# Cross-attention and gated feed-forward block with 4-bit grouped weights

A Trainium2 kernel in raw Bass, and a series of changes to it. Each change is traced through the code, then its result is given.

Setup and the first chunk turn 4-bit weights into F16 high and low halves in `WGU` and `WD`, in 35 units: the Vector engine extracts integers, the Tensor engine forms difference and scale in a pair of PSUM banks chosen by parity, and the Scalar, Vector and Pool engines scale, multiply and split the result. The token loop runs 8 chunks of 256 tokens through projections, attention, layer norm and the feed-forward layer, whose work for one chunk is spread over slices of the next. Products are formed from high and low halves in three passes that accumulate in F32. Every engine runs its own program, and counting semaphores alone order loads, banks and buffers between them.

## The inputs

The reference program's inputs, by name, type and shape:

~~~text
x: float32 [32, 64, 512]
ctx_4096: float32 [32, 64, 512]
L0_xattn_Wq: float32 [512, 512]
L0_xattn_bq: float32 [512]
L0_xattn_Wk: float32 [512, 512]
L0_xattn_bk: float32 [512]
L0_xattn_Wv: float32 [512, 512]
L0_xattn_bv: float32 [512]
L0_xattn_interference: float32 [16, 4, 4]
L0_xattn_amp: float32 [1]
L0_xattn_Wo: float32 [512, 512]
L0_xattn_bo: float32 [512]
L0_ffn_qweight_gu: uint32 [64, 2752]
L0_ffn_qzeros_gu: uint32 [4, 344]
L0_ffn_scales_gu: float32 [4, 2752]
L0_ffn_g_idx_gu: int32 [512]
L0_ffn_qweight_down: uint32 [172, 512]
L0_ffn_qzeros_down: uint32 [10, 64]
L0_ffn_scales_down: float32 [10, 512]
L0_ffn_g_idx_down: int32 [1376]
~~~

## The kernel

This version passes the check below. Parts that the changes do not touch are left out, as marked.

~~~python
import math
from contextlib import ExitStack
import concourse.bass as bass
from concourse import mybir
P = 128
F32 = mybir.dt.float32
F16 = mybir.dt.float16
BF16 = mybir.dt.bfloat16
I32 = mybir.dt.int32
U32 = mybir.dt.uint32
ALU = mybir.AluOpType
ACT = mybir.ActivationFunctionType
AX_X = mybir.AxisListType.X
ABSMAX = bass.bass_isa.ReduceOp.absmax
BATCH, SEQ, DM = 32, 64, 512
HEADS, SUP, DK = 16, 4, 8
INTER, GROUPS_GU, GROUPS_D = 1376, 4, 10
EPS = 1e-5
KB = DM // P
TOK = 256
TILES = TOK // P
NCHUNK = BATCH * SEQ // TOK
NB = TOK // SEQ
SLOTS = NB * HEADS // 4
FB = (INTER + P - 1) // P
UNITS = (FB + 1) // 2
VROW = 36
VCOLS = 2 * DK + 1
PAIR = 2 * KB * 2 * VCOLS
LN_SCALE = 64.0
P_SCALE = 4096.0
TOP = 14
PASSES = ((0, 0), (0, 1), (1, 0))
T_ORDER = ["x2T0", "x2T1", "cT0", "cT1", "xT0", "xT1", "oT0", "oT1"]
T_LAST = [n for n in T_ORDER if n[0] not in "cx" or n[:2] == "x2"]
T_USES = len(T_ORDER)
T_BEFORE = 2
EXTRAS = ((("cT0",), ("cT1",)), ((), ()), (("xT0",), ("xT1",)), (("oT0",), ()))
FFN_UNITS = 12 * 2 * FB + 2 * 2 * 3 * FB
PRE, EACH, TAIL = (24, 24), (24, 6, 18, 24), (12, 16, 14, 18)
BUDGET = list(PRE) + list(EACH) * NB + list(TAIL)
SLICES = len(BUDGET)
ENDS = [sum(BUDGET[:k + 1]) for k in range(SLICES)]
assert ENDS[-1] == FFN_UNITS
IN_BATCH = [[len(PRE) + len(EACH) * b + j for j in range(len(EACH))] for b in range(NB)]
AT_TAIL = [len(PRE) + len(EACH) * NB + j for j in range(len(TAIL))]
WORDER = (1, 2, 0, 3)
GU_COLS = [(h * INTER + c0, n) for h in range(2) for c0, n in ((0, 512), (512, 512), (1024, INTER - 1024))]
PIECES = [[(kb, False, c0, n) for c0, n in GU_COLS[3 * h:3 * h + 3]] for kb in range(KB) for h in range(2)]
PIECES += [[(fb, True, 0, DM) for fb in range(f0, min(f0 + 2, FB))] for f0 in range(0, FB, 2)]
DQ_UNITS = [(i, unit) for i, piece in enumerate(PIECES) for unit in piece]
ND = len(DQ_UNITS)
PARTS = 3
TICKS = ND + 5
PLACES = ["scales", "w0", "w1", "keys", "values"]
TICKS_AT = {"scales": 6, "w0": 6, "w1": 8, "keys": 10, "values": 10}
assert sum(TICKS_AT.values()) == TICKS
def ticks(place):
    before = sum(TICKS_AT[p] for p in PLACES[:PLACES.index(place)])
    return range(before, before + TICKS_AT[place])
def width(block):
    return min(P, INTER - P * block)
def reached(engine, semaphore, value):
    if isinstance(value, int) and value <= 0:
        return
    engine.wait_ge(semaphore, value)
def build(nc, x, ctx_in, Wq, bq, Wk, bk, Wv, bv, interference, amp, Wo, bo,
          qw_gu, qz_gu, sc_gu, gi_gu, qw_d, qz_d, sc_d, gi_d, out):
    with ExitStack() as stack:
        def sb(name, shape, dt):
            return stack.enter_context(nc.sbuf_tensor(name, shape, dt))
        def sem(name):
            return stack.enter_context(nc.semaphore(name))
        WT = sb("WT", [P, 4, 2, KB, DM], F16)
        WGU = sb("WGU", [P, 2, KB, 2 * INTER], F16)
        WD = sb("WD", [P, 2, FB, DM], F16)
# ... lines 77 to 95 left out
        def carve(nbytes, dt, start=None):
            a = at[0] if start is None else start
            if start is None:
                at[0] += nbytes
            assert a % 4 == 0 and nbytes % 4 == 0 and a + nbytes <= arena_bytes, (a, nbytes)
            v = arena[:, a // 4:(a + nbytes) // 4]
            return v if dt == F32 else v.bitcast(dt)
# ... lines 103 to 124 left out
        def carver(start):
            pos = [start]
            def take(nbytes, dt):
                pos[0] += nbytes
                return carve(nbytes, dt, pos[0] - nbytes)
            return take, pos
# ... lines 131 to 145 left out
        PIECE = INTER * 4
# ... lines 147 to 156 left out
        def words(base, start, n):
            assert start + n <= base.shape[1]
            return base[:, start:start + n]
# ... lines 160 to 163 left out
        def temp(n):
            o[0] += n
            return words(WGU_f, o[0] - n, n)
        SCW, ZW = 2 * INTER * GROUPS_GU // P, 2 * INTER // 64
# ... lines 168 to 172 left out
        bank = [stack.enter_context(nc.psum_tensor(f"bank{i}", [P, 512], F32)) for i in range(8)]
        AB, JB, GB, UB = bank[0:4], bank[4:6], bank[6], bank[7]
        MX = maxima[:, 0, 0:11]
        MR = maxima[:, 1, 0:11]
        BD = small[:, 20:31]
        PW = small[:, 31:42]
        SC = small[:, 42:53]
        IV = small[:, 53:64]
        KQ, KK, KV, KSM, KWO, KTANH, KH, KY = (small[:, 64 + i:65 + i] for i in range(8))
        T1, T2, T3, T4 = (small[:, 72 + i:73 + i] for i in range(4))
        MASK = small[:, 76:80]
        AMP = small[:, 80:81]
        NHALF = small[:, 82:83]
        BQR = small[:, 84:92]
        MXC = small[:, 92:92 + NCHUNK]
        KMASK = small[:, 104:108]
        BMASK = small[:, 108:124].rearrange("p (w v k) -> p w v k", w=2, v=2)
        MXQ, MRQ, BDQ, SCQ = (small[:, 124 + 2 * i:126 + 2 * i] for i in range(4))
        GM = small[:, 100:101]
        KEY = small[:, 101:102]
        LIFT = small[:, 102:103]
        S = {n: sem(n) for n in (
            *(f"w_loaded{w}" for w in range(4)), *(f"ctxm_loaded{c}" for c in range(NCHUNK)),
            "const_loaded", "bo_loaded", "sc_loaded", "gi_loaded", "gid_loaded", "z_loaded", "qw_loaded0", "qw_loaded1",
            "pool_const", "pool_iv", "pool_setup", "dve_setup", "gm_ready", "ident16_ready", "vv_zeroed", "sc_zeroed",
            "t_ready", "wmax_done", "wo_permuted", "fold_done", "fold_evicted", "bias_done", "bias_evicted",
            "max_ready", "max_all", "scale_ready", "whi_done", "wlo_done",
            "scw_loaded", "zw_loaded", "wide_ready", "zwide_ready", "sc_table", "z_table", "maxq_ready", "maxq_all", "scq_ready",
            "sc_high", "sc_rest", "hot_ready", "hotd_ready", "zd_ready",
            "d_int", "d_conv0", "d_conv1", "d_gathered", "d_scaled", "d_w", "d_hi", "d_lo",
            "x_loaded", "ctx_loaded", "v_stacked", "y_stored0", "y_stored1",
            "tr_done", "proj_done", "s_done", "pv_done", "wo_done", "g_done", "u_done", "d_done",
            "t_hi", "t_lo", "qk_evicted", "qm_ready", "v_evicted", "v_hi", "v_lo",
            "jrow_ready", "sel_ready", "max_done", "nm_turned", "nm_ready",
            "st_done", "exp_done", "p_hi", "p_lo", "o_step", "o_ready",
            "xres_ready", "x2_part", "lnx_step", "lny_step", "lnx_var", "lny_var", "lnx_rstd", "lny_rstd",
            "xln_ready", "x2ln_ready",
            "tanh_done", "g_freed", "h_ready", "h_hi", "h_lo", "y_ready")}
        tile_rows = lambda a: a.rearrange("b s n -> (b s) n").rearrange("(c t p) n -> c p t n", p=P, t=TILES)
        x_d, c_d, y_d = tile_rows(x), tile_rows(ctx_in), tile_rows(out)
        def ap(base, part, nparts, off, dims):
            a = base[part:part + nparts]
            return bass.AP(a.tensor, a.offset + off, [list(a.ap[0])] + [list(d) for d in dims])
        is_last = lambda c: isinstance(c, int) and c == NCHUNK - 1
        def t_index(c, name):
            if isinstance(c, int) and c < 0:
                return int(name[-1])
            return (T_LAST if is_last(c) else T_ORDER).index(name)
        def t_at(c, name):
            if isinstance(c, int) and c < 0:
                return int(name[-1]) + (1 if name[0] == "c" else 3)
            if isinstance(c, int) and c == NCHUNK:
                return T_BEFORE + (NCHUNK - 1) * T_USES + len(T_LAST) + int(name[-1]) + 1
            return c * T_USES + (T_BEFORE + t_index(c, name) + 1)
        def v_dmas(e, c, first):
            e.wait_ge(S["v_lo"], 2 * c + 2)
            if first:
                e.wait_ge(S["vv_zeroed"], 1)
            row = HEADS * VROW
            for bb in range(2):
                for q in range(2):
                    e.dma_start(ap(vv, 64 * q, 64, (2 * bb + q) * row, [(4 * row, 2), (1, row)]),
                                ap(vsb, 64 * bb, 64, q * row, [(2 * row, 2), (1, row)])).then_inc(S["v_stacked"], 16)
        def sync_chunk(e, c, first=False):
            if first:
                load_ctx(e, 1)
# ... lines 239 to 250 left out
        def load_ctx(e, n):
            e.wait_ge(S["tr_done"], t_at(n - 2, "cT1"))
            e.dma_start(cin, c_d[n]).then_inc(S["ctx_loaded"], 16)
        def store(e, f):
            for t in range(TILES):
                e.wait_ge(S["y_ready"], 2 * f + t + 3)
                e.dma_start(y_d[f, :, t, :], yout[:, t, :]).then_inc(S[f"y_stored{t}"], 16)
# ... lines 258 to 293 left out
        def load_w(e, w):
            e.dma_start(wraw[w], (Wq, Wk, Wv, Wo)[w].rearrange("(g p) n -> p g n", p=P)).then_inc(S[f"w_loaded{w}"], 16)
        def load_ctx_max(e, c):
            e.dma_start(cmax_st[:, c].rearrange("p (t n) -> p t n", t=TILES), c_d[c]).then_inc(S[f"ctxm_loaded{c}"], 16)
        def load_next_piece(e, i):
            e.wait_ge(S["d_int"], units_before(i - 1))
            load_piece(e, i)
        is_gu = lambda i: i < 2 * KB
# ... lines 302 to 315 left out
        def units_before(i):
            return sum(len(piece) for piece in PIECES[:i])
# ... lines 318 to 344 left out
            e.wait_ge(S["fold_evicted"], 4)
            for t in range(TILES):
                pe_transpose_tile(e, -1, f"cT{t}", cin, S["ctx_loaded"], 16)
            pe_ticks(e, "scales")
            pe_ticks(e, "w0")
            pe_ticks(e, "w1")
        def pe_ticks(e, place):
            for n in ticks(place):
                pe_dequant(e, n - 2)
        def dq_banks(n):
            return (JB[0], JB[1]) if n % 2 == 0 else (GB, UB)
        def pe_dequant(e, n):
            if not 0 <= n < ND:
                return
            _, (blk, down, c0, cols) = DQ_UNITS[n]
            m = width(blk) if down else P
            hot, z, sc3, groups = (hot_d, z_d, sc3_d, GROUPS_D) if down else (hot_gu, z_gu, sc3_gu, GROUPS_GU)
            pick = slice(blk * P, blk * P + m)
            diff, scale = dq_banks(n)
            if n == 0:
                e.wait_ge(S["hot_ready"], 1)
                e.wait_ge(S["sc_table"], 16 * PARTS * GROUPS_GU)
                e.wait_ge(S["z_table"], 16 * GROUPS_GU)
                e.wait_ge(S["ident16_ready"], 1)
            if down and blk == 0:
                e.wait_ge(S["hotd_ready"], 1)
                e.wait_ge(S["zd_ready"], 1)
                e.wait_ge(S["sc_high"], 3)
            reached(e, S["d_w"], n - 1)
            e.matmul(scale[0:m, 0:cols], hot[0:64 + groups, pick], sc3[0:64 + groups, c0:c0 + cols], start=True, stop=True)
            e.matmul(diff[0:m, 0:cols], hot[0:groups, pick], z[0:groups, c0:c0 + cols], start=True, stop=False)
            e.wait_ge(S[f"d_conv{n % 2}"], n // 2 + 1)
            e.matmul(diff[0:m, 0:cols], ident16[0:m, 0:m], wbf[n % 2][0:m, 0:cols], start=False, stop=True).then_inc(S["d_gathered"], 1)
        def t_bank(c, name):
            if isinstance(c, int) and c < 0:
                return {"cT0": AB[2], "cT1": AB[3], "xT0": AB[0], "xT1": AB[1]}[name]
            return {"x2T0": GB, "x2T1": UB}.get(name, JB[1])
        def pe_transpose_tile(e, c, name, src, ready, count):
            tb = t_bank(c, name)
            e.wait_ge(ready, count)
            t = int(name[-1])
            for kb in range(KB):
                mm = e.transpose(tb[:, kb * P:(kb + 1) * P], src[:, t, kb * P:(kb + 1) * P], ident[:, :])
            mm.then_inc(S["tr_done"], 1)
        def pe_extras(e, c, names):
            for name in names:
                if name not in (T_LAST if is_last(c) else T_ORDER):
                    continue
                e.wait_ge(S["t_lo"], t_at(c, name) - 1)
                if name[0] == "o":
                    pe_o_transpose(e, c, 0)
                else:
                    src, ready, count = (cin, S["ctx_loaded"], 16 * (c + 2)) if name[0] == "c" else (
                        xln, S["xln_ready"], 2 * (c + 1) + int(name[-1]) + 1)
                    pe_transpose_tile(e, c, name, src, ready, count)
        def pe_project(e, w, G, jb, src):
            for g2 in range(2):
                g = 2 * G + g2
                n = 0
                for kb in range(KB):
                    for sp, mp in PASSES:
                        mm = e.matmul(jb[:, g2 * TOK:(g2 + 1) * TOK], WT[:, w, sp, kb, g * P:(g + 1) * P],
                                      src[:, mp, kb, :], start=(n == 0), stop=(n == 11))
                        n += 1
            mm.then_inc(S["proj_done"], 1)
        def pe_rows(e, w, t, jb, src, done):
            n = 0
            for kb in range(KB):
                for sp, mp in PASSES:
                    mm = e.matmul(jb[:, :], src[:, sp, kb, t * P:(t + 1) * P], WT[:, w, mp, kb, :],
                                  start=(n == 0), stop=(n == 11))
                    n += 1
            mm.then_inc(done, 1)
# ... lines 418 to 449 left out
        def pe_keep_busy(e, k):
            units = 8 if any(k == slot[3] for slot in IN_BATCH) else BUDGET[k]
            for n in range(units):
                if n % 2 == 0:
                    e.matmul((GB, UB)[n % 4 // 2][:, :], WT[:, 0, 0, 0, 0:P], WT[:, 1, 0, 0, :], start=True, stop=True)
        def pe_chunk(e, c, first=False, last=False):
            f = None if first else c - 1
            ffn = iter(()) if first else pe_ffn(e, f)
            spent = [0]
            def ffn_slice(k):
                if first:
                    pe_keep_busy(e, k)
                    return
                while spent[0] < ENDS[k] - 1e-6:
                    cost = next(ffn, None)
                    if cost is None:
                        break
                    spent[0] += cost
# ... lines 468 to 472 left out
            if first:
# ... lines 474 to 482 left out
                e.wait_ge(S["t_lo"], t_at(-1, "xT1"))
                e.wait_ge(S["d_w"], ND)
            else:
                e.wait_ge(S["y_ready"], 2 * c)
# ... lines 487 to 524 left out
        def pe_scores(e, c, b):
# ... lines 526 to 530 left out
            for i in range(KB):
                for n, (qp, kp) in enumerate(PASSES):
                    for a in range(4):
                        rows = slice(32 * a, 32 * a + 32)
                        mm = e.matmul(AB[a][:, i * P:(i + 1) * P],
                                      qm[rows, qp, NB * i + b, :, :].rearrange("p v t -> p (v t)"),
                                      km[rows, kp, NB * i + b, :, :].rearrange("p v t -> p (v t)"),
                                      start=(n == 0), stop=(n == 2))
                        if i == KB - 1 and n == 2:
                            mm.then_inc(S["s_done"], 1)
        def pe_turn_max(e, c, b):
            e.wait_ge(S["max_done"], SLOTS * c + 4 * b + 4)
            e.transpose(AB[0][:, 0:P], nmf[:, :, :].rearrange("p a n -> p (a n)"), ident[:, :]).then_inc(S["nm_turned"], 1)
        def pe_scores_turned(e, c, b):
            e.wait_ge(S["nm_ready"], NB * c + b + 1)
            for i in range(KB):
                for n, (qp, kp) in enumerate(PASSES):
                    for a in range(4):
                        rows = slice(32 * a, 32 * a + 32)
                        e.matmul(AB[a][:, i * P:(i + 1) * P],
                                 km[rows, kp, NB * i + b, :, :].rearrange("p v t -> p (v t)"),
                                 qm[rows, qp, NB * i + b, :, :].rearrange("p v t -> p (v t)"),
                                 start=(i == 0 and n == 0), stop=False)
            for i in range(KB):
                for a in range(4):
                    rows = slice(32 * a, 32 * a + 32)
                    mm = e.matmul(AB[a][:, i * P:(i + 1) * P], sel[rows, i, :], nmT[rows, :], start=False, stop=(i == KB - 1))
                    if i == KB - 1:
                        mm.then_inc(S["st_done"], 1)
        def pe_values(e, c, p):
            if p == 0:
                e.wait_ge(S["v_stacked"], 64 * (c + 1))
                e.wait_ge(S["qk_evicted"], 4 * c + 3)
            else:
                e.wait_ge(S["o_ready"], SLOTS // 2 * c + p)
            for s in (2 * p, 2 * p + 1):
                b, a = s // 4, s % 4
                e.wait_ge(S["p_lo"], SLOTS * c + s + 1)
                for i in range(KB):
                    at = (KB * (s % 2) + i) * 2 * VCOLS
                    for n, (part, v0) in enumerate(((0, 0), (1, 0), (0, VROW // 2))):
                        mm = e.matmul(JB[0][:, at:at + 2 * VCOLS], phl[:, a, part, i * P:(i + 1) * P],
                                      vv[:, b, :, 4 * i + a, v0:v0 + VCOLS], start=(n == 0), stop=(n == 2))
            mm.then_inc(S["pv_done"], 2)
        def pe_o_transpose(e, c, pair):
            tb = t_bank(c, f"oT{pair}")
            e.wait_ge(S["o_ready"], SLOTS // 2 * c + 4 * pair + 4)
            e.wait_ge(S["t_lo"], t_at(c, f"oT{pair}") - 1)
            for b2 in range(2):
                for hh in range(2):
                    k = 2 * b2 + hh
                    mm = e.transpose(tb[:, k * P:(k + 1) * P], obuf[:, 2 * pair + b2, hh * P:(hh + 1) * P], ident[:, :])
            mm.then_inc(S["tr_done"], 1)
# ... lines 584 to 595 left out
        def act_hi(e, c, name):
            e.wait_ge(S["tr_done"], t_at(c, name))
            src, dst, scale = halves(c, name)
            if name.startswith("oT"):
                for b2 in range(2):
                    ins = e.activation(dst[b2][0], src[b2], ACT.Copy)
            else:
                ins = e.activation(dst[0], src, ACT.Copy, scale=scale)
            ins.then_inc(S["t_hi"], 1)
        def dve_lo(e, c, name):
            e.wait_ge(S["t_hi"], t_at(c, name))
            src, dst, scale = halves(c, name)
            if name.startswith("oT"):
                for b2 in range(2):
                    ins = e.scalar_tensor_tensor(dst[b2][1], src[b2], scale, dst[b2][0], ALU.mult, ALU.subtract)
            else:
                ins = e.scalar_tensor_tensor(dst[1], src, scale, dst[0], ALU.mult, ALU.subtract)
            ins.then_inc(S["t_lo"], 1)
        def ffn_slots():
            g, u, spent = [], [], 0
            for n in range(UNITS):
                k = 12 * min(2, FB - 2 * n)
                g.append(spent + k)
                u.append(spent + 2 * k)
                spent += 2 * k
            d = [spent + 6 * FB, spent + 12 * FB]
            where = lambda x: min(k for k in range(SLICES) if ENDS[k] > x - 1e-6)
            return [where(v) for v in g], [where(v) for v in u], [where(v) for v in d]
        G_AT, U_AT, D_AT = ffn_slots()
        def act_setup(e):
            e.wait_ge(S["bias_done"], 1)
            e.activation(bv_row[:, :], bank[5][:, :], ACT.Copy)
            e.activation(bqk[:, :, :].rearrange("p a b -> p (a b)"), bank[4][:, 0:8], ACT.Copy).then_inc(S["bias_evicted"], 1)
            for i, w in enumerate(WORDER):
                if w == 3:
# ... lines 631 to 645 left out
        def act_permute(e):
            e.wait_ge(S["w_loaded3"], 16)
            for g in range(KB):
                for hh in range(2):
                    for j in range(2):
                        for a in range(2):
                            at = (4 * hh + 2 * j + a) * 64
                            ins = e.activation(wop[g][:, at:at + 64].rearrange("p (i q d) -> p i q d", i=KB, q=2),
                                               ap(wraw[3][:, g], 0, P, 64 * hh + 32 * a + j, [(128, KB), (2, 2), (4, 8)]), ACT.Copy)
            ins.then_inc(S["wo_permuted"], 1)
        def act_ticks(e, place):
            for n in ticks(place):
                if n % 2:
                    dequant_conv(lambda out, src: e.activation(out, src, ACT.Copy), e, n)
                act_dequant_scaled(e, n - 2)
                act_dequant_hi(e, n - 4)
        def act_whi(e, i):
            w = WORDER[i]
            e.activation(WT[:, w, 0], wraw[w], ACT.Copy, scale=SC[:, w:w + 1]).then_inc(S["whi_done"], 1)
        def act_scale_part(e, i):
            if i == 0:
                e.wait_ge(S["sc_loaded"], 16 * PARTS)
            else:
                e.wait_ge(S["sc_rest"], i)
            e.activation(sc3_d[0:96 - 32 * i, :], (scd if i == 0 else rest_d)[0:96 - 32 * i, :], ACT.Copy).then_inc(S["sc_high"], 1)
        def act_dequant_hi(e, n):
            if not 0 <= n < ND:
                return
            _, (blk, down, c0, cols) = DQ_UNITS[n]
            m = width(blk) if down else P
            dst = WD[0:m, 0, blk, :] if down else WGU[:, 0, blk, c0:c0 + cols]
            e.wait_ge(S["d_w"], n + 1)
            e.activation(dst, dq[n % 4][0:m, 0:cols], ACT.Copy).then_inc(S["d_hi"], 1)
        def act_dequant_scaled(e, n):
            if not 0 <= n < ND:
                return
            _, (blk, down, c0, cols) = DQ_UNITS[n]
            m = width(blk) if down else P
            if n == 0:
                e.wait_ge(S["scq_ready"], 1)
            e.wait_ge(S["d_gathered"], n + 1)
            reached(e, S["d_lo"], n - 3)
            e.activation(dq[n % 4][0:m, 0:cols], dq_banks(n)[0][0:m, 0:cols], ACT.Copy,
                         scale=SCQ[0:m, 1:2] if down else SCQ[0:m, 0:1]).then_inc(S["d_scaled"], 1)
        def dequant_conv(copy, e, n):
            if not 0 <= n < ND:
                return
            _, (blk, down, c0, cols) = DQ_UNITS[n]
            m = width(blk) if down else P
            e.wait_ge(S["d_int"], n + 1)
            reached(e, S["d_gathered"], n - 1)
            copy(wbf[n % 2][0:m, 0:cols], wint[n % 2][0:m, 0:cols]).then_inc(S[f"d_conv{n % 2}"], 1)
        def act_qk(e, c, i, w, G):
            e.wait_ge(S["proj_done"], 6 * c + i + 1)
            if w == 1:
                reached(e, S["p_lo"], SLOTS * c - 3 + G)
            else:
                e.wait_ge(S["qm_ready"], 4 * c + G + 1)
            if isinstance(c, int) and c == 0 and G == 0:
                e.wait_ge(S["wlo_done"], 1 if w == 1 else 4)
            for g2 in range(2):
                g = 2 * G + g2
                src = (JB if w == 0 else AB)[G][:, g2 * TOK:(g2 + 1) * TOK]
                e.activation(pring[:, G, g2 * TOK:(g2 + 1) * TOK], src, ACT.Identity,
                             bias=bqk[:, w, g:g + 1], scale=(KQ if w == 0 else KK))
                for v in range(2):
                    ins = e.activation((qm, km)[w][:, 0, NB * g:NB * g + NB, v, :], src.rearrange("p (n t) -> p n t", n=NB),
                                       ACT.Identity, bias=BMASK[:, w, v, g:g + 1], scale=KMASK[:, 2 * w + v:2 * w + v + 1])
            ins.then_inc(S["qk_evicted"], 1)
        def act_ffn(e, f, slot):
            for u in range(UNITS):
                blocks = min(2, FB - 2 * u)
                m, cols = width(2 * u), blocks * TOK
                if G_AT[u] == slot:
                    e.wait_ge(S["g_done"], UNITS * f + u + 1)
                    if u >= 2:
                        e.wait_ge(S["h_lo"], UNITS * f + u - 1)
                    e.activation(hbuf[0:m, u % 2, 0:cols], GB[0:m, 0:cols], ACT.Tanh,
                                 scale=KTANH[0:m]).then_inc(S["tanh_done"], 1)
                if U_AT[u] + 1 == slot:
                    e.wait_ge(S["h_ready"], UNITS * f + u + 1)
                    e.activation(hT[0:m, 0, 2 * u:2 * u + blocks, :].rearrange("p a t -> p (a t)"),
                                 hbuf[0:m, u % 2, 0:cols], ACT.Copy).then_inc(S["h_hi"], 1)
        def act_slot(e, c, k, first):
            if not first:
                act_ffn(e, c - 1, k)
        def act_copy_max(e, c, b):
            e.wait_ge(S["nm_turned"], NB * c + b + 1)
            e.activation(nmT[:, :], AB[0][:, 0:P], ACT.Copy).then_inc(S["nm_ready"], 1)
        def act_exp(e, c, s):
            a = s % 4
            e.wait_ge(S["st_done"], SLOTS * c + s + 1)
            reached(e, S["p_lo"], SLOTS * c + s - 3)
            e.activation(pring[:, a, :], AB[a][:, :], ACT.Exp, bias=LIFT, scale=KSM).then_inc(S["exp_done"], 1)
        def act_p_hi(e, c, s):
            a = s % 4
            e.wait_ge(S["exp_done"], SLOTS * c + s + 1)
            reached(e, S["pv_done"], SLOTS * c + 2 * (s // 2 - 1))
            e.activation(phl[:, a, 0, :], pring[:, a, :], ACT.Copy).then_inc(S["p_hi"], 1)
        def act_v_hi(e, c):
            for t in range(TILES):
                e.wait_ge(S["v_evicted"], 2 * c + t + 1)
                reached(e, S["v_stacked"], 64 * c)
                e.activation(ap(vsb[:, t], 0, P, 0, [(VROW, HEADS), (HEADS * VROW, 2), (1, 16)]),
                             pring[:, 2 + t, :].rearrange("p (h q n) -> p h q n", h=HEADS, q=2), ACT.Copy).then_inc(S["v_hi"], 1)
        def act_chunk(e, c, first=False, last=False):
            act_qk(e, c, 0, 1, 0)
            if first:
# ... lines 754 to 801 left out
        def link(e, ins):
            n_setup[0] += 1
            ins.then_inc(S["dve_setup"], 1)
            e.wait_ge(S["dve_setup"], n_setup[0])
# ... lines 806 to 920 left out
        def dve_wlo(e, i):
            w = WORDER[i]
            e.wait_ge(S["whi_done"], i + 1)
            e.scalar_tensor_tensor(WT[:, w, 1], wraw[w], SC[:, w:w + 1], WT[:, w, 0], ALU.mult, ALU.subtract).then_inc(S["wlo_done"], 1)
        def dve_tables(e):
            e.wait_ge(S["pool_const"], 1)
            e.tensor_copy(ident16[:, :], ident[:, :]).then_inc(S["ident16_ready"], 1)
            e.wait_ge(S["scw_loaded"], 16)
            e.tensor_reduce(MXQ[:, 0:1], scw, AX_X, ALU.max, apply_absolute_value=True)
# ... lines 930 to 937 left out
            link(e, ins)
            e.tensor_scalar(zw[0:32, :], zintw[0:32, :], -1.0, -1.0, ALU.mult, ALU.add).then_inc(S["zwide_ready"], 1)
            e.wait_ge(S["sc_loaded"], 16 * PARTS)
            e.tensor_reduce(MXQ[0:GROUPS_D, 1:2], scd[0:GROUPS_D, :], AX_X, ALU.max, apply_absolute_value=True).then_inc(S["maxq_ready"], 1)
        def dve_hot_gu(e):
# ... lines 943 to 945 left out
            link(e, e.tensor_scalar(g, h, 0.0, float(GROUPS_GU), ALU.is_lt, ALU.mult))
            link(e, e.tensor_tensor(h, h, g, ALU.add))
            link(e, e.tensor_scalar(h, h, 0.0, float(GROUPS_GU - 1), ALU.max, ALU.min))
            e.tensor_scalar(hot_gu[0:96, :], h, GM[0:96], None, ALU.is_equal).then_inc(S["hot_ready"], 1)
            e.wait_ge(S["maxq_all"], 1)
            link(e, e.tensor_scalar(BDQ, MRQ, 16.0, 1e-30, ALU.mult, ALU.max))
            link(e, e.tensor_scalar(BDQ.bitcast(I32), BDQ.bitcast(I32), 0x7F800000, None, ALU.bitwise_and))
            e.tensor_scalar(SCQ.bitcast(I32), BDQ.bitcast(I32), -1.0, float((254 + TOP) << 23), ALU.mult, ALU.add).then_inc(S["scq_ready"], 1)
        def dve_hot_d(e):
            h, g = hot_f[0:96, :], gidx_d[0:96, :]
            e.wait_ge(S["gid_loaded"], 16)
            link(e, e.tensor_copy(h, g.bitcast(I32)))
            link(e, e.tensor_scalar(g, h, 0.0, float(GROUPS_D), ALU.is_lt, ALU.mult))
            link(e, e.tensor_tensor(h, h, g, ALU.add))
            link(e, e.tensor_scalar(h, h, 0.0, float(GROUPS_D - 1), ALU.max, ALU.min))
            e.tensor_scalar(hot_d[0:96, :], h, GM[0:96], None, ALU.is_equal).then_inc(S["hotd_ready"], 1)
        def dve_ticks(e, place):
            for n in ticks(place):
                dve_dequant_int(e, n)
                dve_dequant_w(e, n - 3)
        def dve_zeros_d(e):
            e.wait_ge(S["z_loaded"], 16)
            for k in range(8):
                ins = e.tensor_scalar(ap(zint_d, 0, GROUPS_D, k, [(8, DM // 8)]), zraw_d[0:GROUPS_D, :], 4 * k, 15,
                                      ALU.logical_shift_right, ALU.bitwise_and)
            link(e, ins)
            e.tensor_scalar(z_d[0:GROUPS_D, 0:DM], zint_d[0:GROUPS_D, 0:DM], -1.0, -1.0, ALU.mult, ALU.add).then_inc(S["zd_ready"], 1)
        def dve_dequant_int(e, n):
            if not 0 <= n < ND:
                return
            i, (blk, down, c0, cols) = DQ_UNITS[n]
            m = width(blk) if down else P
            if n == units_before(i):
                earlier = sum(piece_loads(k) for k in range(i % 2, i + 1, 2))
                e.wait_ge(S[f"qw_loaded{i % 2}"], 16 * earlier)
            reached(e, S[f"d_conv{n % 2}"], n // 2)
            at_col = (blk % 2) * DM if down else c0 % INTER
            e.tensor_scalar(wint[n % 2][0:m, 0:cols], qw_st[i % 2][0:m, at_col:at_col + cols],
                            smalli[0:m, 1:2].bitcast(U32), 15,
                            ALU.logical_shift_right, ALU.bitwise_and).then_inc(S["d_int"], 1)
        def dve_dequant_w(e, n):
            if not 0 <= n < ND:
                return
            _, (blk, down, c0, cols) = DQ_UNITS[n]
            m = width(blk) if down else P
            w = dq[n % 4][0:m, 0:cols]
            e.wait_ge(S["d_scaled"], n + 1)
            e.tensor_tensor(w, w, dq_banks(n)[1][0:m, 0:cols], ALU.mult).then_inc(S["d_w"], 1)
        def ln_stats(e, which, c, t, src):
            k, step = t + (2 if which == "y" else 0), S[f"ln{which}_step"]
            e.bn_stats(stats[:, k, :], src).then_inc(step, 1)
            e.wait_ge(step, 4 * c + 2 * t + 1)
            e.memset(T4, 0.0)
            e.bn_aggr(mv[:, k, :], stats[:, k, :]).then_inc(step, 1)
            e.wait_ge(step, 4 * c + 2 * t + 2)
            e.tensor_scalar(vareps[:, k:k + 1], mv[:, k, 1:2], EPS, LN_SCALE ** -2, ALU.add, ALU.mult).then_inc(S[f"ln{which}_var"], 1)
        def ln_apply(e, which, c, t, src, done):
            k = t + (2 if which == "y" else 0)
            e.wait_ge(S[f"ln{which}_rstd"], 2 * c + t + 1)
            e.tensor_scalar(xln[:, t, :], src, mv[:, k, 0:1], rstd[:, k:k + 1], ALU.subtract, ALU.mult).then_inc(done, 1)
        def dve_mask(e, c, n, w, G):
            e.wait_ge(S["qk_evicted"], 4 * c + n + 1)
            dst = (qm, km)[w][:, :, 8 * G:8 * G + 8]
            src = pring[:, G, :].rearrange("p (n t) -> p n t", n=8)
            for v in range(2):
                mk = MASK[:, 2 * w + v:2 * w + v + 1]
                ins = e.scalar_tensor_tensor(dst[:, 1, :, v, :], src, mk, dst[:, 0, :, v, :], ALU.mult, ALU.subtract)
            ins.then_inc(S["qm_ready"], 1)
        def dve_o(e, c, p):
            b, a, k = p // 2, 2 * (p % 2), p % 2
            e.wait_ge(S["pv_done"], SLOTS * c + 2 * p + 2)
            e.reciprocal(rinv[:, k, :], ap(JB[0], 0, P, VCOLS - 1, [(VCOLS, 16)])).then_inc(S["o_step"], 1)
            e.wait_ge(S["o_step"], SLOTS // 2 * c + p + 1)
            if p in (0, 4) and not (isinstance(c, int) and c == 0):
# ... lines 1020 to 1025 left out
        def dve_ffn(e, f, slot):
            for u in range(UNITS):
# ... lines 1028 to 1030 left out
                if G_AT[u] == slot:
                    e.wait_ge(S["tanh_done"], UNITS * f + u + 1)
                    e.scalar_tensor_tensor(hb, hb, 1.0, GB[0:m, 0:cols], ALU.add, ALU.mult).then_inc(S["g_freed"], 1)
                if U_AT[u] == slot:
                    e.wait_ge(S["u_done"], UNITS * f + u + 1)
                    e.wait_ge(S["g_freed"], UNITS * f + u + 1)
                    e.scalar_tensor_tensor(hb, hb, KH[0:m], UB[0:m, 0:cols], ALU.mult, ALU.mult).then_inc(S["h_ready"], 1)
            for t in range(TILES):
                if D_AT[t] == slot:
                    e.wait_ge(S["d_done"], 2 * f + t + 1)
                    if is_last(f):
                        e.wait_ge(S[f"y_stored{t}"], 16 * f)
                    e.scalar_tensor_tensor(yout[:, t, :], (GB, UB)[t][:, :], KY, x2[:, t, :], ALU.mult, ALU.add).then_inc(S["y_ready"], 1)
        def dve_slot(e, c, k, first):
            if not first:
                dve_ffn(e, c - 1, k)
        def dve_max(e, c, s):
            a = s % 4
            e.wait_ge(S["s_done"], SLOTS * c + s + 1)
            e.tensor_reduce(nmf[:, a, 0:8], AB[a][:, :].rearrange("p (n k) -> p n k", n=8), AX_X, ALU.max,
                            negate=True).then_inc(S["max_done"], 1)
        def dve_stats_next(e, c):
            e.wait_ge(S["x_loaded"], 16 * (c + 2))
            for t in range(TILES):
                ln_stats(e, "x", c + 1, t, xin[:, t, :])
        def dve_apply_next(e, c, first):
            for t in range(TILES):
                e.wait_ge(S["tr_done"], t_at(-1, f"xT{t}") if first else t_at(c, f"x2T{t}"))
                ln_apply(e, "x", c + 1, t, xin[:, t, :], S["xln_ready"])
        def dve_v(e, c, t, turn):
            e.wait_ge(S["proj_done"], 6 * c + turn)
            reached(e, S["p_lo"], SLOTS * c - 1 + t)
            e.scalar_tensor_tensor(pring[:, 2 + t, :], AB[2 + t][:, :], KV, bv_row[:, :], ALU.mult, ALU.add).then_inc(S["v_evicted"], 1)
        def dve_v_lo(e, c):
            for t in range(TILES):
                e.wait_ge(S["v_hi"], 2 * c + t + 1)
                e.tensor_tensor(ap(vsb[:, t], 0, P, 18, [(VROW, HEADS), (HEADS * VROW, 2), (1, 16)]),
                                pring[:, 2 + t, :].rearrange("p (h q n) -> p h q n", h=HEADS, q=2),
                                ap(vsb[:, t], 0, P, 0, [(VROW, HEADS), (HEADS * VROW, 2), (1, 16)]), ALU.subtract).then_inc(S["v_lo"], 1)
        def dve_chunk(e, c, first=False, last=False):
            if first:
                for t in range(TILES):
# ... lines 1073 to 1127 left out
            for t in range(TILES):
                e.wait_ge(S["wo_done"], 2 * c + t + 1)
                e.wait_ge(S["xres_ready"], 2 * c + t + 1)
                e.scalar_tensor_tensor(x2[:, t, :], JB[t][:, :], KWO, xres[:, t, :], ALU.mult, ALU.add).then_inc(S["x2_part"], 1)
                e.wait_ge(S["x2_part"], 2 * c + t + 1)
                ln_stats(e, "y", c, t, x2[:, t, :])
# ... lines 1134 to 1139 left out
        def pool_link(e, ins):
            n_pool[0] += 1
            ins.then_inc(S["pool_setup"], 1)
            e.wait_ge(S["pool_setup"], n_pool[0])
# ... lines 1144 to 1169 left out
            e.partition_all_reduce(MR, MX, P, ABSMAX).then_inc(S["max_all"], 1)
            pool_ln(e, "x", 0)
            pool_ticks(e, "scales")
            e.wait_ge(S["fold_done"], 4)
            e.memset(vv_words, 0.0).then_inc(S["vv_zeroed"], 1)
            pool_ticks(e, "w0")
            pool_ticks(e, "w1")
        def pool_ticks(e, place):
            for n in ticks(place):
                if n % 2 == 0:
                    dequant_conv(e.tensor_copy, e, n)
                pool_dequant_lo(e, n - 5)
        def pool_dequant_lo(e, n):
            if not 0 <= n < ND:
                return
            _, (blk, down, c0, cols) = DQ_UNITS[n]
            m = width(blk) if down else P
            hi, lo = ((WD[0:m, i, blk, :] if down else WGU[:, i, blk, c0:c0 + cols]) for i in range(2))
            e.wait_ge(S["d_hi"], n + 1)
            e.tensor_tensor(lo, dq[n % 4][0:m, 0:cols], hi, ALU.subtract).then_inc(S["d_lo"], 1)
        def pool_ln(e, which, c):
            for t in range(TILES):
                k = t + (2 if which == "y" else 0)
                e.wait_ge(S[f"ln{which}_var"], 2 * c + t + 1)
                e.tensor_tensor(rstd[:, k:k + 1], vareps[:, k:k + 1], NHALF, ALU.pow).then_inc(S[f"ln{which}_rstd"], 1)
        def pool_xres(e, c):
            for t in range(TILES):
                e.tensor_tensor(xres[:, t, :], xin[:, t, :], bo_row[:, :], ALU.add).then_inc(S["xres_ready"], 1)
        def pool_ffn(e, f, slot):
            for u in range(UNITS):
                if U_AT[u] + 1 == slot:
                    blocks = min(2, FB - 2 * u)
                    m, cols = width(2 * u), blocks * TOK
                    flat = lambda i: hT[0:m, i, 2 * u:2 * u + blocks, :].rearrange("p a t -> p (a t)")
                    e.wait_ge(S["h_hi"], UNITS * f + u + 1)
                    e.tensor_tensor(flat(1), hbuf[0:m, u % 2, 0:cols], flat(0), ALU.subtract).then_inc(S["h_lo"], 1)
        def pool_slot(e, c, k, first):
            if not first:
                pool_ffn(e, c - 1, k)
        def pool_p_lo(e, c, s):
            a = s % 4
            e.wait_ge(S["p_hi"], SLOTS * c + s + 1)
            e.tensor_tensor(phl[:, a, 1, :], pring[:, a, :], phl[:, a, 0, :], ALU.subtract).then_inc(S["p_lo"], 1)
        def pool_chunk(e, c, first=False, last=False):
            if first:
                pool_ticks(e, "keys")
# ... lines 1216 to 1243 left out
        def _(sp):
            sync_setup(sp)
            sync_chunk(sp, 0, first=True)
            with sp.Fori(1, NCHUNK - 2) as c:
                sync_chunk(sp, c)
            for c in (NCHUNK - 2, NCHUNK - 1):
                sync_chunk(sp, c)
            store(sp, NCHUNK - 1)
            for t in range(TILES):
                sp.wait_ge(S[f"y_stored{t}"], 16 * NCHUNK)
        @block.tensor
        def _(pe):
            pe_setup(pe)
            pe_chunk(pe, 0, first=True)
            pe.wait_ge(S["d_lo"], ND)
            with pe.Fori(1, NCHUNK - 1, 2) as c:
                pe_chunk(pe, c)
# ... lines 1261 to 1268 left out
        def _(act):
            act_setup(act)
            act_chunk(act, 0, first=True)
            act.wait_ge(S["d_lo"], ND)
            with act.Fori(1, NCHUNK - 1, 2) as c:
                act_chunk(act, c)
# ... lines 1275 to 1280 left out
        def _(dve):
            dve_setup(dve)
            dve_chunk(dve, 0, first=True)
            with dve.Fori(1, NCHUNK - 1, 2) as c:
                dve_chunk(dve, c)
                dve_chunk(dve, c + 1)
            dve_chunk(dve, NCHUNK - 1, last=True)
            dve_lo(dve, NCHUNK, "x2T0"), dve_lo(dve, NCHUNK, "x2T1")
            for slot in range(SLICES + 1):
                dve_ffn(dve, NCHUNK - 1, slot)
        @block.gpsimd
        def _(pool):
            pool_setup(pool)
            pool_chunk(pool, 0, first=True)
            with pool.Fori(1, NCHUNK - 1, 2) as c:
                pool_chunk(pool, c)
                pool_chunk(pool, c + 1)
            pool_chunk(pool, NCHUNK - 1, last=True)
            for slot in range(SLICES + 1):
                pool_ffn(pool, NCHUNK - 1, slot)
_INS = ["x", "ctx_4096", "L0_xattn_Wq", "L0_xattn_bq", "L0_xattn_Wk", "L0_xattn_bk", "L0_xattn_Wv", "L0_xattn_bv",
# ... lines 1302 to 1304 left out
def kernel(**inputs):
# ... lines 1306 to 1310 left out
    for name in _INS:
        a = np.ascontiguousarray(inputs[name])
        arrays[f"in_{name}"] = a
        args.append(nc.dram_tensor(f"in_{name}", a.shape, mybir.dt.from_np(a.dtype), kind="ExternalInput").ap())
    out = nc.dram_tensor("out_y", (BATCH, SEQ, DM), F32, kind="ExternalOutput").ap()
# ... lines 1316 to 1319 left out
~~~

## The check

Each version is built for the chip and then run in the instruction-level simulator with its race detector on. The run must end, and the outputs must be finite and agree with the reference within bounds. A version can fail by a data race (a PSUM bank conflict among them), a semaphore race, a deadlock, NaN or inf, wrong values, a read of memory that it has not written, or a refusal by the build. The simulator fills memory that was never written with NaN and refuses most reads of bytes that still belong to an earlier tile.

## Change 1, to the kernel above

~~~diff
--- before.py
+++ after.py
@@ -199,7 +199,7 @@
             "max_ready", "max_all", "scale_ready", "whi_done", "wlo_done",
             "scw_loaded", "zw_loaded", "wide_ready", "zwide_ready", "sc_table", "z_table", "maxq_ready", "maxq_all", "scq_ready",
             "sc_high", "sc_rest", "hot_ready", "hotd_ready", "zd_ready",
-            "d_int", "d_conv0", "d_conv1", "d_gathered", "d_scaled", "d_w", "d_hi", "d_lo",
+            "d_int", "d_conv0", "d_conv1", "d_gathered", "d_scale", "d_scaled", "d_w", "d_hi", "d_lo",
             "x_loaded", "ctx_loaded", "v_stacked", "y_stored0", "y_stored1",
             "tr_done", "proj_done", "s_done", "pv_done", "wo_done", "g_done", "u_done", "d_done",
             "t_hi", "t_lo", "qk_evicted", "qm_ready", "v_evicted", "v_hi", "v_lo",
@@ -370,11 +370,13 @@
                 e.wait_ge(S["hotd_ready"], 1)
                 e.wait_ge(S["zd_ready"], 1)
                 e.wait_ge(S["sc_high"], 3)
-            reached(e, S["d_w"], n - 1)
-            e.matmul(scale[0:m, 0:cols], hot[0:64 + groups, pick], sc3[0:64 + groups, c0:c0 + cols], start=True, stop=True)
+            reached(e, S["d_scaled"], n - 1)
             e.matmul(diff[0:m, 0:cols], hot[0:groups, pick], z[0:groups, c0:c0 + cols], start=True, stop=False)
             e.wait_ge(S[f"d_conv{n % 2}"], n // 2 + 1)
             e.matmul(diff[0:m, 0:cols], ident16[0:m, 0:m], wbf[n % 2][0:m, 0:cols], start=False, stop=True).then_inc(S["d_gathered"], 1)
+            reached(e, S["d_w"], n - 1)
+            e.matmul(scale[0:m, 0:cols], hot[0:64 + groups, pick], sc3[0:64 + groups, c0:c0 + cols],
+                     start=True, stop=True).then_inc(S["d_scale"], 1)
         def t_bank(c, name):
             if isinstance(c, int) and c < 0:
                 return {"cT0": AB[2], "cT1": AB[3], "xT0": AB[0], "xT1": AB[1]}[name]
@@ -990,6 +992,7 @@
             m = width(blk) if down else P
             w = dq[n % 4][0:m, 0:cols]
             e.wait_ge(S["d_scaled"], n + 1)
+            e.wait_ge(S["d_scale"], n + 1)
             e.tensor_tensor(w, w, dq_banks(n)[1][0:m, 0:cols], ALU.mult).then_inc(S["d_w"], 1)
         def ln_stats(e, which, c, t, src):
             k, step = t + (2 if which == "y" else 0), S[f"ln{which}_step"]
~~~

The change moves the `scale` matmul of `pe_dequant` behind the two `diff` matmuls, gives it a semaphore `d_scale` on which `dve_dequant_w` also waits, and starts `diff` on `d_scaled` instead of `d_w`. Two things are to be checked: whether `d_scaled` at `n - 1` means the `diff` bank has been read for unit n - 2, and whether `dve_dequant_w` reads the `scale` bank only after its matmul.

`act_dequant_scaled` reads `dq_banks(n)[0]` and raises `d_scaled` once per unit, in unit order. `dq_banks` alternates by parity, so unit n shares its banks with unit n - 2. A count of n - 1 covers units 0 to n - 2: for unit 2 the wait is 1, which is unit 0's read of `JB[0]`. For units 0 and 1 the counts are -1 and 0, which `reached` skips, because no earlier unit used the pair. The `diff` bank is free when PE restarts it.

The `scale` matmul stands behind `reached(e, S["d_w"], n - 1)`, so `dve_dequant_w` has read that bank for unit n - 2. The matmul itself raises `d_scale`, once per unit, and `dve_dequant_w` waits for n + 1, which includes unit n. PE's wait for unit n needs `dve_dequant_w` of unit n - 2, which needs `d_scale` at n - 1; PE raised that count two units earlier. No circle forms, and each bank is read after its own matmul.

Verdict: it passes the check.

Result: the version passed the check.

## Change 2, on top of change 1

~~~diff
--- before.py
+++ after.py
@@ -199,7 +199,7 @@
             "max_ready", "max_all", "scale_ready", "whi_done", "wlo_done",
             "scw_loaded", "zw_loaded", "wide_ready", "zwide_ready", "sc_table", "z_table", "maxq_ready", "maxq_all", "scq_ready",
             "sc_high", "sc_rest", "hot_ready", "hotd_ready", "zd_ready",
-            "d_int", "d_conv0", "d_conv1", "d_gathered", "d_scale", "d_scaled", "d_w", "d_hi", "d_lo",
+            "d_int", "d_conv", "d_zeros", "d_sub", "d_gathered", "d_scale", "d_scaled", "d_w", "d_hi", "d_lo",
             "x_loaded", "ctx_loaded", "v_stacked", "y_stored0", "y_stored1",
             "tr_done", "proj_done", "s_done", "pv_done", "wo_done", "g_done", "u_done", "d_done",
             "t_hi", "t_lo", "qk_evicted", "qm_ready", "v_evicted", "v_hi", "v_lo",
@@ -351,6 +351,7 @@
         def pe_ticks(e, place):
             for n in ticks(place):
                 pe_dequant(e, n - 2)
+        on_vector = lambda n: n % 2 == 1
         def dq_banks(n):
             return (JB[0], JB[1]) if n % 2 == 0 else (GB, UB)
         def pe_dequant(e, n):
@@ -370,10 +371,14 @@
                 e.wait_ge(S["hotd_ready"], 1)
                 e.wait_ge(S["zd_ready"], 1)
                 e.wait_ge(S["sc_high"], 3)
-            reached(e, S["d_scaled"], n - 1)
-            e.matmul(diff[0:m, 0:cols], hot[0:groups, pick], z[0:groups, c0:c0 + cols], start=True, stop=False)
-            e.wait_ge(S[f"d_conv{n % 2}"], n // 2 + 1)
-            e.matmul(diff[0:m, 0:cols], ident16[0:m, 0:m], wbf[n % 2][0:m, 0:cols], start=False, stop=True).then_inc(S["d_gathered"], 1)
+            reached(e, S["d_sub" if on_vector(n) else "d_scaled"], n // 2)
+            if on_vector(n):
+                e.matmul(diff[0:m, 0:cols], hot[0:groups, pick], z[0:groups, c0:c0 + cols],
+                         start=True, stop=True).then_inc(S["d_zeros"], 1)
+            else:
+                e.matmul(diff[0:m, 0:cols], hot[0:groups, pick], z[0:groups, c0:c0 + cols], start=True, stop=False)
+                e.wait_ge(S["d_conv"], n // 2 + 1)
+                e.matmul(diff[0:m, 0:cols], ident16[0:m, 0:m], wbf[n % 2][0:m, 0:cols], start=False, stop=True).then_inc(S["d_gathered"], 1)
             reached(e, S["d_w"], n - 1)
             e.matmul(scale[0:m, 0:cols], hot[0:64 + groups, pick], sc3[0:64 + groups, c0:c0 + cols],
                      start=True, stop=True).then_inc(S["d_scale"], 1)
@@ -657,8 +662,6 @@
             ins.then_inc(S["wo_permuted"], 1)
         def act_ticks(e, place):
             for n in ticks(place):
-                if n % 2:
-                    dequant_conv(lambda out, src: e.activation(out, src, ACT.Copy), e, n)
                 act_dequant_scaled(e, n - 2)
                 act_dequant_hi(e, n - 4)
         def act_whi(e, i):
@@ -679,13 +682,13 @@
             e.wait_ge(S["d_w"], n + 1)
             e.activation(dst, dq[n % 4][0:m, 0:cols], ACT.Copy).then_inc(S["d_hi"], 1)
         def act_dequant_scaled(e, n):
-            if not 0 <= n < ND:
+            if not 0 <= n < ND or on_vector(n):
                 return
             _, (blk, down, c0, cols) = DQ_UNITS[n]
             m = width(blk) if down else P
             if n == 0:
                 e.wait_ge(S["scq_ready"], 1)
-            e.wait_ge(S["d_gathered"], n + 1)
+            e.wait_ge(S["d_gathered"], n // 2 + 1)
             reached(e, S["d_lo"], n - 3)
             e.activation(dq[n % 4][0:m, 0:cols], dq_banks(n)[0][0:m, 0:cols], ACT.Copy,
                          scale=SCQ[0:m, 1:2] if down else SCQ[0:m, 0:1]).then_inc(S["d_scaled"], 1)
@@ -695,8 +698,8 @@
             _, (blk, down, c0, cols) = DQ_UNITS[n]
             m = width(blk) if down else P
             e.wait_ge(S["d_int"], n + 1)
-            reached(e, S["d_gathered"], n - 1)
-            copy(wbf[n % 2][0:m, 0:cols], wint[n % 2][0:m, 0:cols]).then_inc(S[f"d_conv{n % 2}"], 1)
+            reached(e, S["d_gathered"], n // 2)
+            copy(wbf[n % 2][0:m, 0:cols], wint[n % 2][0:m, 0:cols]).then_inc(S["d_conv"], 1)
         def act_qk(e, c, i, w, G):
             e.wait_ge(S["proj_done"], 6 * c + i + 1)
             if w == 1:
@@ -963,6 +966,7 @@
             e.tensor_scalar(hot_d[0:96, :], h, GM[0:96], None, ALU.is_equal).then_inc(S["hotd_ready"], 1)
         def dve_ticks(e, place):
             for n in ticks(place):
+                dve_dequant_sub(e, n - 2)
                 dve_dequant_int(e, n)
                 dve_dequant_w(e, n - 3)
         def dve_zeros_d(e):
@@ -980,18 +984,34 @@
             if n == units_before(i):
                 earlier = sum(piece_loads(k) for k in range(i % 2, i + 1, 2))
                 e.wait_ge(S[f"qw_loaded{i % 2}"], 16 * earlier)
-            reached(e, S[f"d_conv{n % 2}"], n // 2)
+            reached(e, S["d_sub" if on_vector(n) else "d_conv"], n // 2)
             at_col = (blk % 2) * DM if down else c0 % INTER
             e.tensor_scalar(wint[n % 2][0:m, 0:cols], qw_st[i % 2][0:m, at_col:at_col + cols],
                             smalli[0:m, 1:2].bitcast(U32), 15,
                             ALU.logical_shift_right, ALU.bitwise_and).then_inc(S["d_int"], 1)
+        def dve_dequant_sub(e, n):
+            if not 0 <= n < ND or not on_vector(n):
+                return
+            _, (blk, down, c0, cols) = DQ_UNITS[n]
+            m = width(blk) if down else P
+            e.wait_ge(S["d_int"], n + 1)
+            e.wait_ge(S["d_zeros"], n // 2 + 1)
+            reached(e, S["d_lo"], n - 3)
+            e.scalar_tensor_tensor(dq[n % 4][0:m, 0:cols], wint[n % 2][0:m, 0:cols], 1.0,
+                                   dq_banks(n)[0][0:m, 0:cols], ALU.mult, ALU.add).then_inc(S["d_sub"], 1)
         def dve_dequant_w(e, n):
             if not 0 <= n < ND:
                 return
             _, (blk, down, c0, cols) = DQ_UNITS[n]
             m = width(blk) if down else P
             w = dq[n % 4][0:m, 0:cols]
-            e.wait_ge(S["d_scaled"], n + 1)
+            if on_vector(n):
+                e.wait_ge(S["d_sub"], n // 2 + 1)
+                e.wait_ge(S["d_scale"], n + 1)
+                e.scalar_tensor_tensor(w, w, SCQ[0:m, 1:2] if down else SCQ[0:m, 0:1],
+                                       dq_banks(n)[1][0:m, 0:cols], ALU.mult, ALU.mult).then_inc(S["d_w"], 1)
+                return
+            e.wait_ge(S["d_scaled"], n // 2 + 1)
             e.wait_ge(S["d_scale"], n + 1)
             e.tensor_tensor(w, w, dq_banks(n)[1][0:m, 0:cols], ALU.mult).then_inc(S["d_w"], 1)
         def ln_stats(e, which, c, t, src):
@@ -1179,7 +1199,7 @@
             pool_ticks(e, "w1")
         def pool_ticks(e, place):
             for n in ticks(place):
-                if n % 2 == 0:
+                if not on_vector(n):
                     dequant_conv(e.tensor_copy, e, n)
                 pool_dequant_lo(e, n - 5)
         def pool_dequant_lo(e, n):
~~~

The change lets odd units skip the 16-bit conversion: `dve_dequant_sub` adds `wint` to the zeros in PSUM, `dve_dequant_w` applies both scales, and several semaphores now count units of one parity. Two things are to be checked: whether each `n // 2` count on `d_sub`, `d_scaled`, `d_conv` and `d_gathered` covers the intended unit, and whether the order in `dve_ticks` lets every wait in `pe_dequant` be met.

Even units alone raise `d_scaled`, `d_conv` and `d_gathered`; odd units alone raise `d_sub`. For unit 6, `n // 2` is 3, which covers units 0, 2 and 4: `d_scaled` frees `diff`, `d_gathered` frees `wbf[0]`, `d_conv` frees `wint[0]`. For unit 5 it is 2, units 1 and 3, so `d_sub` frees `diff` and `wint[1]`. Waits on `n // 2 + 1` add the unit itself.

At tick 7 `dve_ticks` runs the subtraction of unit 5, the integers of unit 7, then the weights of unit 4. PE's unit 4 needs `d_scaled` at 2, `d_conv` at 3 after tick 4's integers, and `d_w` at 3 from tick 5. Its unit 5 needs `d_sub` at 2 from tick 5 and `d_w` at 4 from tick 6.

The subtraction waits for `d_int` at 6, a semaphore count that orders its read of `wint[1]` after the write of unit 5's integers on that engine. Unit 7's integers need `d_sub` at 3, raised by the call just before. No wait points to a later tick.

Verdict: it passes the check.

Result: the version passed the check.

## Change 3, on top of change 2

~~~diff
--- before.py
+++ after.py
@@ -682,7 +682,7 @@
             e.wait_ge(S["d_w"], n + 1)
             e.activation(dst, dq[n % 4][0:m, 0:cols], ACT.Copy).then_inc(S["d_hi"], 1)
         def act_dequant_scaled(e, n):
-            if not 0 <= n < ND or on_vector(n):
+            if not 0 <= n < ND:
                 return
             _, (blk, down, c0, cols) = DQ_UNITS[n]
             m = width(blk) if down else P
~~~

The change drops the `on_vector(n)` test from `act_dequant_scaled`, so the Scalar engine handles odd units as well as even ones. Two things are to be checked: whether `d_scaled` and `d_gathered` still count the units that the `n // 2` waits assume, and whether every write of `dq[n % 4]` for an odd unit is ordered against `dve_dequant_sub` and `dve_dequant_w`.

In the version it starts from, only even units raise `d_gathered`; an odd unit ends its single `diff` matmul with `d_zeros`. For unit 1 the activation waits for `d_gathered` at `n // 2 + 1`, which is 1, the count of unit 0. `d_scaled` now rises for odd units too: a count of 2 means units 0 and 1, where `pe_dequant` takes it for units 0 and 2. Neither count means what its waits assume.

After unit 0's gather PE issues that unit's `scale` matmul and then the zeros of unit 1 into `GB`. `reached` skips `d_w` at -1 and `d_sub` at 0, so nothing holds them. Activation, released by unit 0's `d_gathered`, reads `GB` for unit 1 and never waits for `d_zeros`. The write and the read of that bank are unordered.

The same activation writes `dq[1]`, which `dve_dequant_sub` also writes, with no order between them. That partner waits for `d_zeros`, raised by the zeros matmul itself, so the bank is met first.

Verdict: it fails with a data race.

Result: the version failed with a data race.

~~~text
PsumBankConflict: PSUM bank conflict (core 0): Activation READ(bank6) and the earlier PE WRITE(bank6) both use PSUM bank 6, partitions 0-31, and nothing orders them: the earlier instruction is PE instruction #88 and engine Activation is only synchronized with PE instructions through #86. Two engines may not access one 2048-byte PSUM bank within the same 32-partition quadrant at the same time, reads included and whether or not their bytes overlap (here partitions 0-127 on PE and 0-127 on Activation): the bank is one single-ported RAM per partition and the hardware does not arbitrate. On trn2 the NEFF runs to completion and NRT reports TRAINIUM_NC_ERROR_TYPE_PSUM_COLLISION (NRT_EXEC_COMPLETED_WITH_ERR, code 1004), a colliding read can return corrupted data and a colliding Activation or DVE write is mostly dropped; measured for every pairing of a PE write, an Activation read or write and a DVE read or write in one block, clean across quadrants and across banks. Order the two with a semaphore wait, or put them on different banks. (neuron-cc's scheduler fences such pairs, in a pass concourse does not run; Tile serializes the accesses to each PSUM bank.)
[cut]
~~~

## Change 4, to the kernel above

~~~diff
--- before.py
+++ after.py
@@ -683,7 +683,7 @@
             m = width(blk) if down else P
             if n == 0:
                 e.wait_ge(S["scq_ready"], 1)
-            e.wait_ge(S["d_gathered"], n + 1)
+            e.wait_ge(S["d_gathered"], n // 2 + 1)
             reached(e, S["d_lo"], n - 3)
             e.activation(dq[n % 4][0:m, 0:cols], dq_banks(n)[0][0:m, 0:cols], ACT.Copy,
                          scale=SCQ[0:m, 1:2] if down else SCQ[0:m, 0:1]).then_inc(S["d_scaled"], 1)
~~~

The change lowers the count of `d_gathered` for which `act_dequant_scaled` waits from `n + 1` to `n // 2 + 1`. Two things are to be checked: whether that count means both `diff` matmuls of unit n have finished when the activation reads `dq_banks(n)[0]`, and whether `d_scaled` at `n + 1` still tells `dve_dequant_w` that the `scale` matmul of unit n is complete.

`d_gathered` rises once per unit, on the last `diff` matmul, so unit n is covered only by n + 1. The new count is 1 for unit 0 and 1 for unit 1. Unit 1 is still covered, because `act_ticks` at tick 3 first calls `dequant_conv` for unit 3, which waits for `d_gathered` at 2. Tick 4 is even and has no such call. There `act_dequant_scaled` for unit 2 waits for 2, which is units 0 and 1, and reads `JB[0]`.

PE's unit 2 writes `JB[0]` behind `reached(e, S["d_w"], n - 1)`, a count of 1. That is `dve_dequant_w` of unit 0, which follows only the activation of unit 0. The read does not wait for the matmuls and the matmuls do not wait for the read, so the bank is shared unordered.

At the second place `d_scaled` at 3 now implies only two gathered units, so `JB[1]` can be read before unit 2's `scale` matmul. That read comes after the activation's read of `JB[0]`, since that activation raises the count.

Verdict: it fails with a data race.

Result: the version failed with a data race.

~~~text
PsumBankConflict: PSUM bank conflict (core 0): PE WRITE(bank4) and the earlier Activation READ(bank4) both use PSUM bank 4, partitions 0-31, and nothing orders them: the earlier instruction is Activation instruction #61 and engine PE is only synchronized with Activation instructions through #58. Two engines may not access one 2048-byte PSUM bank within the same 32-partition quadrant at the same time, reads included and whether or not their bytes overlap (here partitions 0-127 on Activation and 0-127 on PE): the bank is one single-ported RAM per partition and the hardware does not arbitrate. On trn2 the NEFF runs to completion and NRT reports TRAINIUM_NC_ERROR_TYPE_PSUM_COLLISION (NRT_EXEC_COMPLETED_WITH_ERR, code 1004), a colliding read can return corrupted data and a colliding Activation or DVE write is mostly dropped; measured for every pairing of a PE write, an Activation read or write and a DVE read or write in one block, clean across quadrants and across banks. Order the two with a semaphore wait, or put them on different banks. (neuron-cc's scheduler fences such pairs, in a pass concourse does not run; Tile serializes the accesses to each PSUM bank.)
[cut]
~~~
